# A change to a kernel

A Trainium2 kernel in raw Bass. Each change is traced through the code before it is run; then its result is given, and at the end why.

## The inputs

From the reference program:

~~~python
kernel_name = 'mk_metaformer_d4_conv_nhwc256_r4_f9f41d'
~~~

The reference program's inputs, by name, type and shape:

~~~text
x: float32 [2, 16, 16, 64]
L0_conv_in_proj_w: float32 [64, 256]
L0_conv_conv_w: float32 [128, 128, 3, 3]
L0_conv_conv_b: float32 [128]
L0_conv_xproj_w: float32 [192, 128]
L0_conv_dt_w: float32 [4, 128, 16]
L0_conv_dt_b: float32 [4, 128]
L0_conv_A_logs: float32 [4, 128, 16]
L0_conv_Ds: float32 [4, 128]
L0_conv_out_proj_w: float32 [128, 64]
L0_ffn_Wr: float32 [64, 8]
L0_ffn_br: float32 [8]
L0_ffn_ln_g: float32 [8, 64]
L0_ffn_ln_b: float32 [8, 64]
L0_ffn_W1: float32 [8, 64, 256]
L0_ffn_b1: float32 [8, 256]
L0_ffn_W2: float32 [8, 256, 64]
L0_ffn_b2: float32 [8, 64]
L1_conv_qkv_w: float32 [192, 64]
L1_conv_qkv_b: float32 [192]
L1_conv_proj_w: float32 [64, 64]
L1_conv_proj_b: float32 [64]
L1_conv_rpb: float32 [8, 13, 13]
L1_ffn_Wg: float32 [64, 8]
L1_ffn_bg: float32 [8]
L1_ffn_W1: float32 [8, 64, 256]
L1_ffn_b1: float32 [8, 256]
L1_ffn_W2: float32 [8, 256, 64]
L1_ffn_b2: float32 [8, 64]
L2_conv_W1: float32 [64, 16]
L2_conv_b1: float32 [16]
L2_conv_W2: float32 [16, 36]
L2_conv_b2: float32 [36]
L2_ffn_gate_w: float32 [64, 8]
L2_ffn_gate_b: float32 [8]
L2_ffn_w1: float32 [8, 64, 256]
L2_ffn_b1: float32 [8, 256]
L2_ffn_w2: float32 [8, 256, 64]
L2_ffn_b2: float32 [8, 64]
L3_conv_W: float32 [64, 64]
L3_ffn_gate_w: float32 [64, 16]
L3_ffn_gate_b: float32 [16]
L3_ffn_w1: float32 [16, 64, 128]
L3_ffn_w2: float32 [16, 64, 128]
L3_ffn_w3: float32 [16, 128, 64]
~~~

## The kernel

This version passes the check below. Parts that the changes do not touch are left out, as marked.

~~~python
from contextlib import ExitStack
import concourse.bass as bass
from concourse import mybir
import numpy as np
ALU = mybir.AluOpType
ACT = mybir.ActivationFunctionType
F32 = mybir.dt.float32
BF16 = mybir.dt.bfloat16
X_AXIS = mybir.AxisListType.X
P = 128
BATCH, SIDE, CH = 2, 16, 64
TOKENS = BATCH * SIDE * SIDE
TB = TOKENS // P
HALVES = P // CH
BANK = 512
BIG = 1.0e30
FLT_MAX = 3.4028234663852886e38
INNER, STATE, RANK, DIRS = 128, 16, 16, 4
# ... lines 19 to 25 left out
HC_SLOTS = 4
PAD = SIDE + 2
HEADS, HEAD_CH, WIN = 8, 8, 7
KEY_ROWS = 11
KEYS = KEY_ROWS * SIDE
# ... lines 31 to 37 stand in the diff
E_OF = [8, 8, 8, 16]
LN_OF_FFN = [1, 3, 5, 7]
EPS = [1e-6, 1e-5, 1e-6, 1e-5, 1e-6, 1e-5, 1e-6, 1e-5]
RING = 8
W1_CHUNKS = [(1, 0), (2, 0), (3, 0), (3, 2048)]
# ... lines 43 to 46 left out
def build(nc, d, out):
    ctx = ExitStack()
    with ctx:
        def sb(name, shape, dt=F32):
            return ctx.enter_context(nc.sbuf_tensor(name, shape, dt))
        def sem(name):
            return ctx.enter_context(nc.semaphore(name))
        ps = ctx.enter_context(nc.psum_tensor("ps", [P, 8, BANK], F32))
        def bank(i):
            return ps[:, i, :]
# ... lines 57 to 62 left out
        def k32(name):
            o, n = C32_AT[name]
            return c32[:, o:o + n]
# ... lines 66 to 68 left out
        ident, anti, stack_i = k32("ident"), k32("anti"), k32("stack_i")
        to_scan, anti_to_scan = k32("to_scan"), k32("anti_to_scan")
        state_sum = k32("state_sum").rearrange("p (m c) -> p m c", c=32)
        tap_sum = k32("tap_sum").rearrange("p (r c) -> p r c", c=CH)
        window = k32("window").rearrange("p (q k) -> p q k", k=KEYS)
        ident16, tri16, ones16 = k16("ident"), k16("tri"), k16("ones")
# ... lines 75 to 81 stand in the diff
        def col(name, i=0):
            o = COLS_AT[name][0] + i
            return cols[:, o:o + 1]
        def colv(name):
            o, n = COLS_AT[name]
            return cols[:, o:o + n]
        def row(name):
            o, n = ROWS_AT[name]
            return rows[:, o:o + n]
        x = sb("x", [P, 9, TB, CH])
        xn = sb("xn", [P, TB, HALVES * CH])
        xt = sb("xt", [P, TOKENS])
# ... lines 94 to 100 left out
        aexp = sb("aexp", [P, 64])
        aneg = sb("aneg", [P, 64])
        w_out = sb("w_out", [P, CH])
        idle = sb("idle", [P, 512], BF16)
        log_from, log_at = sb("log_from", [P, 1]), sb("log_at", [P, 1])
# ... lines 106 to 112 stand in the diff
        w_i1 = sb("w_i1", [P, INV_HID])
        w_i2 = sb("w_i2", [P, 5, P])
        w_pt = sb("w_pt", [P, CH])
        arena = sb("arena", [P, ARENA])
        def view(at, n):
            return arena[:, at:at + n]
# ... lines 119 to 135 left out
        z_ = [view(25088, 512)] + [sb(f"z_{k}", [P, 512])[:] for k in range(1, DIRS)]
        z1 = [view(30720, 512)] + [sb(f"z1_{k}", [P, 512])[:] for k in range(1, DIRS)]
        zmax = view(14848, 2048).rearrange("p (k l) -> p k l", k=DIRS)
        zmin = [view(16896, 512)] + [xn.rearrange("p t c -> p (t c)"), xt[:], sb("zmin_3", [P, 512])[:]]
# ... lines 140 to 146 left out
        w1_parts = {1: [view(o, 1024).bitcast(BF16) for o in (11264, 12288)],
                    2: [view(o, 1024).bitcast(BF16) for o in (13312, 14336)],
                    3: [view(o, 2048).bitcast(BF16) for o in (15360, 17408)]}
        stage = view(29320, 2048)
# ... lines 151 to 161 stand in the diff
        ih = view(23176, 512)
        prod = view(23688, 5 * 512).rearrange("p (r l) -> p r l", r=5)
        lg = sb("lg", [P, 64]); dl = sb("dl", [P, 64]); c1 = sb("c1", [P, 64]); oh1 = sb("oh1", [P, 64])
        d2 = sb("d2", [P, 64]); g2 = sb("g2", [P, 64]); c2 = sb("c2", [P, 64]); oh2 = sb("oh2", [P, 64])
        ex = sb("ex", [P, 64]); ww = sb("ww", [P, 64]); wr1 = sb("wr1", [P, 64]); wr2 = sb("wr2", [P, 64])
        m1 = sb("m1", [P, TB]); i1 = sb("i1", [P, TB]); m2 = sb("m2", [P, TB]); i2 = sb("i2", [P, TB])
        th = sb("th", [P, TB]); wa = sb("wa", [P, TB]); wc = sb("wc", [P, TB])
        oh16 = sb("oh16", [P, 32], BF16)
        wp = sb("wp", [P, TB, 48], BF16)
# ... lines 171 to 177 stand in the diff
        xt_padded, w_i2_padded = sem("xt_padded"), sem("w_i2_padded")
        xt_ps, xt_sb, resid = sem("xt_ps"), [sem("xt_sb_act"), sem("xt_sb_dve")], sem("resid")
        zeroed = sem("zeroed")
        zmax_ready, square_ready, log_at_ready = sem("zmax_ready"), sem("square_ready"), sem("log_at_ready")
        half_c1_set = sem("half_c1_set")
        prep_ps, fdt_ps, aexp_ready, aneg_ready = sem("prep_ps"), sem("fdt_ps"), sem("aexp_ready"), sem("aneg_ready")
        fdt_sb, bias_seen, w1_scaled = sem("fdt_sb"), sem("bias_seen"), sem("w1_scaled")
        xi_ps, z_ps, xp_ready, conv_ps, u0_ready = sem("xi_ps"), sem("z_ps"), sem("xp_ready"), sem("conv_ps"), sem("u0_ready")
        zs_ready = sem("zs_ready")
        rev_ps, u_ready, dts_ps, delta_ready = sem("rev_ps"), sem("u_ready"), sem("dts_ps"), sem("delta_ready")
        delta_u_ready, rest_ready = [sem("delta_u_dve"), sem("delta_u_pool")], sem("rest_ready")
        abs_ready, z_ready, log_ready, z1_ready = sem("abs_ready"), sem("z_ready"), sem("log_ready"), sem("z1_ready")
        w_staged, w_rest, w_split = sem("w_staged"), sem("w_rest"), sem("w_split")
        x_rest_ready, x_last_ready, x_twice = sem("x_rest_ready"), sem("x_last_ready"), sem("x_twice")
        zmin_ready, u_back_ready = sem("zmin_ready"), sem("u_back_ready")
        b1f_ready, hc_last = sem("b1f_ready"), sem("hc_last")
        lost_ready, log1p_ready, relu_ready = sem("lost_ready"), [sem("log1p_dve"), sem("log1p_pool")], sem("relu_ready")
        stacked = [sem("stacked0"), sem("stacked1")]
        bc_ps, bc_sb, diag_ready = sem("bc_ps"), sem("bc_sb"), sem("diag_ready")
        dspread, uspread, exp_done = sem("dspread"), sem("uspread"), sem("exp_done")
        mul_done, scan_done, hc_done, sum_done = sem("mul_done"), sem("scan_done"), sem("hc_done"), sem("sum_done")
        gated_ready, proj_ps = sem("gated_ready"), sem("proj_ps")
        logits, gap, gap_act, w_ready, wt_ps, wt_sb = (sem(n) for n in ("logits", "gap", "gap_act", "w_ready", "wt_ps", "wt_sb"))
        hid_ps, hid_ready, y_ready, wb_ps, wb_sb, comb = (sem(n) for n in ("hid_ps", "hid_ready", "y_ready", "wb_ps", "wb_sb", "comb"))
        acc_ready, out_ps, gate_ready = sem("acc_ready"), sem("out_ps"), sem("gate_ready")
        oh_ready, count_ps = sem("oh_ready"), sem("count_ps")
        bias_ready = sem("bias_ready")
        qk_ps, v_ps, q_sb, k_sb, v_sb = (sem(n) for n in ("qk_ps", "v_ps", "q_sb", "k_sb", "v_sb"))
        score, masked, negmax, prob, pt_ps, pt_sb, pv = (sem(n) for n in ("score", "masked", "negmax", "prob", "pt_ps", "pt_sb", "pv"))
        inverse, normed, apr_ps = (sem(n) for n in ("inverse", "normed", "apr_ps"))
        at_sb = [sem("at_sb_dve"), sem("at_sb_act")]
        ih_ps, ih_sb, pad_ready, wq_ps, prod_ready, inv_ps = (sem(n) for n in ("ih_ps", "ih_sb", "pad_ready", "wq_ps", "prod_ready", "inv_ps"))
        stored = sem("stored")
        block = ctx.enter_context(nc.Block())
        def high(v2d):
            return v2d.bitcast(BF16).rearrange("p (l two) -> p l two", two=2)[:, :, 1]
        def tiles(v, n=TB):
            return v.rearrange("p (t e) -> p t e", t=n)
        def spread_last(v, n):
# ... lines 217 to 231 stand in the diff
            return v.rearrange("p (b h w) -> p b h w", b=2, h=SIDE)
        def delta_u(eng, k):
            if k:
                eng.wait_ge(u_ready, 1)
                eng.wait_ge(u_back_ready, 2)
            eng.wait_ge(delta_ready, k + 1)
            eng.tensor_tensor(dd[:, k, 1], dd[:, k, 0], u[:, k], ALU.mult).then_inc(u_made(k)[0], 1)
        def u_made(k):
            return delta_u_ready[k // 2], k % 2 + 1
        def lost(eng, k):
            eng.wait_ge(z1_ready, k + 1)
            eng.tensor_tensor(z1[k], zmax[:, k], z1[k], ALU.subtract).then_inc(lost_ready, 1)
        def log1p(eng, k):
            on = int(k > 0)
            eng.wait_ge(lost_ready, k + 1)
            eng.wait_ge(log_ready, k + 1)
            eng.tensor_tensor(z1[k], z1[k], dd[:, k, 1], ALU.add).then_inc(log1p_ready[on], 1)
        pair_tiles = [[(2 * (i % 2) + s, (i % PAIRS_PER_DIR) // 2) for s in range(2)] for i in range(PAIRS)]
        @block.sync
        def _(sp):
            def get(name, dst, src):
                sp.dma_start(dst, src).then_inc(load[name], 16)
# ... lines 254 to 265 left out
            def stack(k):
                if k == 1:
                    sp.wait_ge(lost_ready, DIRS)
                    sp.wait_ge(log_ready, DIRS)
                if k >= 2:
                    sp.wait_ge(dspread, 2 * PAIRS_PER_DIR * (k - 1))
                    sp.wait_ge(uspread, PAIRS_PER_DIR * (k - 1))
                for part in range(PARTS):
                    if part == 0:
                        sp.wait_ge(*u_made(k))
                    else:
                        sp.wait_ge(rest_ready, 2 * k + part)
                    src = dd[:, k] if part == 0 else res[:, k % 2, part - 1]
                    sp.dma_start(stk[32 * part:32 * part + 32, k % 2], src).then_inc(stacked[k % 2], 16)
# ... lines 280 to 282 left out
            stack(0)
            get("w2_0", w2[0], d["w2_0"])
            get("rpb", bias[:], d["rpb"])
            stack(1)
            get("w_qk", w_qk[:], d["w_qk"])
            get("w_v", w_v[:], d["w_v"])
            get("w_pr", w_pr[:], d["w_pr"])
            stack(2)
# ... lines 291 to 294 left out
            stack(3)
# ... lines 296 to 307 left out
        def _(pool):
# ... lines 309 to 314 left out
            pool.memset(xt[:], 0.0).then_inc(xt_padded, 1)
            pool.memset(xp, 0.0).then_inc(zeroed, 1)
            pool.memset(da.rearrange("p b s (i l) -> p (b s i) l", l=SEQ)[:, :, 0:1], 0.0).then_inc(zeroed, 1)
            pool.memset(log_from[:], LOG_FROM).then_inc(zeroed, 1)
# ... lines 319 to 322 left out
            pool.memset(w1[0:CH, :], 0.0).then_inc(zeroed, 1)
# ... lines 324 to 328 left out
            for i in range(PAIRS - HC_ON_DVE):
# ... lines 330 to 338 left out
                pool.tensor_tensor(hc[:, i % HC_SLOTS], states[i % 4], c_all, ALU.mult).then_inc(hc_done, 1)
# ... lines 340 to 354 left out
            for q in range(2):
                outside = window[:, q].unsqueeze(1).to_broadcast([P, HEADS, KEYS])
                pool.tensor_tensor(bias[:, q], bias[:, q], outside, ALU.add).then_inc(bias_ready, 1)
# ... lines 358 to 360 left out
            pool.memset(view(22528, 2 * PAD * PAD), 0.0).then_inc(zeroed, 1)
            pool.memset(ih, 1.0).then_inc(zeroed, 1)
            pool.wait_ge(zeroed, 6)
            pool.memset(view(26248, 2048)[0:KEY_HALF], 0.0).then_inc(zeroed, 1)
            pool.wait_ge(zeroed, 7)
            for n in range(2, 8):
# ... lines 367 to 371 left out
                if n == 2:
                    for h in range(HEADS):
                        pool.wait_ge(inverse, h + 1)
                        w = pr[:, TB * (h % 4):TB * (h % 4) + TB]
                        pool.tensor_tensor(w, w, spread_last(rrec[:, TB * h:TB * h + TB], KEYS), ALU.mult).then_inc(normed, 1)
        @block.scalar
        def _(act):
            act.wait_ge(xt_padded, 1)
            def turned(n):
                m = P if n % 2 else CH
                act.wait_ge(xt_ps, 2 * n + 1)
                act.activation(xt[0:m, 0:SEQ], turn_bank(n, 0)[0:m, 0:SEQ], ACT.Copy).then_inc(xt_sb[0], 1)
                if n in (3, 5, 7):
                    act.activation(x_last[CH:P, 0:SEQ], turn_bank(n, 0)[CH:P, 0:SEQ], ACT.Copy).then_inc(x_twice, 1)
                    act.wait_ge(xt_sb[1], n + 1)
                    act.activation(x_last[CH:P, SEQ:], turn_bank(n, 1)[CH:P, 0:SEQ], ACT.Copy).then_inc(x_twice, 1)
# ... lines 388 to 393 left out
            act.activation(u[:, 0], bank(3), ACT.Silu, bias=col("conv_b")).then_inc(u0_ready, 1)
            act.preload_act_table_set("natural_log_exp_and_others")
            act.wait_ge(zeroed, 3)
            act.activation(log_at[:], log_from[:], ACT.Ln, bias=1.0).then_inc(log_at_ready, 1)
            def bc_copy(q):
# ... lines 399 to 401 left out
                act.activation(bc[:, q // 2, q % 2], bank(7), ACT.Copy).then_inc(bc_sb, 1)
            def log_of(k):
                act.wait_ge(zmax_ready, k + 1)
                act.activation(dd[:, k, 1], zmax[:, k], ACT.Ln, bias=1.0).then_inc(log_ready, 1)
            def square(k):
                act.wait_ge(zmin_ready, k + 1)
                act.activation(z_[k], zmin[k], ACT.Square, bias=half_c1[:]).then_inc(square_ready, 1)
            for k in range(DIRS):
                act.wait_ge(dts_ps, k + 1)
                act.activation(dd[:, k, 1], bank(k), ACT.Abs, bias=col("dt_b", k)).then_inc(abs_ready, 1)
                act.wait_ge(abs_ready, k + 1)
                act.activation(z_[k], dd[:, k, 1], ACT.Exp, scale=-1.0).then_inc(z_ready, 1)
                act.activation(dd[:, k, 0], bank(k), ACT.Relu, bias=col("dt_b", k)).then_inc(relu_ready, 1)
                if k == 0:
                    log_of(0)
                if k == 1:
# ... lines 418 to 421 left out
                    act.activation(aneg[:], aexp[:], ACT.Copy, scale=-1.0).then_inc(aneg_ready, 1)
            act.wait_ge(rev_ps, 1)
            act.activation(u[:, 1], bank(5), ACT.Copy).then_inc(u_back_ready, 1)
            act.activation(grid(u[:, 3]), columns_first(bank(5)), ACT.Copy).then_inc(u_back_ready, 1)
# ... lines 426 to 429 left out
            for i in range(PAIRS):
                k, ii = divmod(i, PAIRS_PER_DIR)
                if i == 0:
                    act.wait_ge(aneg_ready, 1)
                    act.wait_ge(zeroed, 2)
                if i >= 2:
                    act.wait_ge(scan_done, i - 1)
                for s, (g, m) in enumerate(pair_tiles[i]):
                    act.wait_ge(dspread, 2 * i + s + 1)
                    q = 16 * k + PER_GROUP * g + m
                    act.activation(da[:, i % 2, s].rearrange("p (b l) -> p b l", b=2)[:, :, 1:SEQ],
                                   bank(s).rearrange("p (b l) -> p b l", b=2)[:, :, 1:SEQ],
                                   ACT.Exp, scale=aneg[:, q:q + 1]).then_inc(exp_done, 1)
# ... lines 443 to 446 left out
            def weight_split(c, step):
                f, first = W1_CHUNKS[c]
                act.wait_ge(w_rest, 2 * c + step + 1)
                act.activation(w1_parts[f][step][:, first:first + 2048], high(stage), ACT.Copy).then_inc(w_split, 1)
            def experts(f, func):
                base, base_w = 16 * f, 4 * f
                for j in range(16):
# ... lines 454 to 458 left out
                    b1 = b1f[:, blk:blk + 1] if f == 0 else col(f"b1_{f}", blk)
                    act.activation(hid[:, j % RING], bank(1 + j % 4), func, bias=b1).then_inc(hid_ready, 1)
# ... lines 461 to 467 left out
                    if j == 2 and f < 2:
                        act.wait_ge(gap, f + 1)
                        act.activation(th[:], m2[:], ACT.Tanh, scale=-0.5).then_inc(gap_act, 1)
# ... lines 471 to 473 left out
            def weight_copy(base_w, p):
                act.wait_ge(wb_ps, base_w + p + 1)
                act.activation(wb[:, p], bank(7), ACT.Copy).then_inc(wb_sb, 1)
            act.wait_ge(bias_seen, 1)
            for e in range(8):
                o = w1[CH:P, 2 * e * P:(2 * e + 2) * P]
                last = act.activation(o, o, ACT.Copy, scale=col("ln_g", e)[CH:P])
            last.then_inc(w1_scaled, 1)
            act.preload_act_table(ACT.Gelu)
            turned(1)
            act.wait_ge(b1f_ready, 1)
# ... lines 485 to 495 stand in the diff
                    act.wait_ge(pt_ps, 2 * (h - 4) + 2)
# ... lines 497 to 506 stand in the diff
            experts(1, ACT.Gelu)
            act.preload_act_table(ACT.Exp)
            turned(4)
            act.wait_ge(zeroed, 6)
            act.wait_ge(xt_sb[0], 5)
            act.wait_ge(xt_sb[1], 5)
            act.activation(xpp[0:CH, :, 1:SIDE + 1, 1:SIDE + 1],
                           xt[0:CH].rearrange("p (b h w) -> p b h w", b=2, h=SIDE), ACT.Copy).then_inc(pad_ready, 1)
            act.wait_ge(ih_ps, 1)
            act.activation(ih[0:INV_HID], bank(1)[0:INV_HID], ACT.Identity,
                           bias=col("b_i1")[0:INV_HID]).then_inc(ih_sb, 1)
# ... lines 518 to 525 left out
            for j in range(16):
# ... lines 527 to 530 left out
                if j == 2:
                    act.wait_ge(gap, 4)
                    act.activation(th[:], m2[:], ACT.Tanh, scale=-0.5).then_inc(gap_act, 1)
# ... lines 534 to 538 left out
        def _(pe):
# ... lines 540 to 569 left out
            pe.matmul(bank(1), w_in[:, 0:INNER], xt[:], start=True, stop=True).then_inc(xi_ps, 1)
            pe.matmul(bank(2), w_in[:, INNER:], xt[:], start=True, stop=True).then_inc(z_ps, 1)
# ... lines 572 to 600 left out
            pe.wait_ge(zeroed, 4)
# ... lines 602 to 654 left out
            def experts(f):
# ... lines 656 to 671 left out
                def products(wanted):
                    for part in range(PARTS):
# ... lines 674 to 678 left out
                        for b, blk in wanted:
                            last = pe.matmul(bank(b), w1_parts[f][part // 2][:, blk * P:(blk + 1) * P],
                                             high((xt[:], x_rest, x_last)[part]), start=(part == 0), stop=(part == PARTS - 1),
                                             skip_group_check=True)
                            if part == PARTS - 1 and (f < 3 or blk >= 16):
                                last.then_inc(hid_ps, 1)
                def hidden(p):
# ... lines 686 to 691 left out
                    for q in range(per):
                        j = per * p + q
                        if f < 3:
# ... lines 695 to 699 left out
                            else:
                                pe.matmul(bank(1 + j % 4), w1[:, blk * P:(blk + 1) * P], xt[:], start=True, stop=True)\
# ... lines 702 to 706 left out
                def down(p, between=False):
# ... lines 708 to 711 left out
                    for q in range(per):
# ... lines 713 to 718 left out
                        last = pe.matmul(ps[o:o + CH, 5 + p % 2, :], w2[f][:, blk], hid[:, j % RING],
                                         start=(q < 2), stop=(q >= per - 2), skip_group_check=True)
# ... lines 721 to 752 left out
                for t in range(TB):
                    pe.matmul(bank(0)[:, t * CH:(t + 1) * CH], acc[:, t * P:(t + 1) * P], stack_i,
                              start=(t == 0), stop=False, skip_group_check=True)
                pe.wait_ge(comb, base_w + pairs)
                for t in range(TB):
                    last = pe.matmul(bank(0)[:, t * CH:(t + 1) * CH], tmp[:, (pairs - 1) % 2, t * P:(t + 1) * P], stack_i,
                                     start=False, stop=(t == TB - 1), skip_group_check=True)
                last.then_inc(out_ps, 1)
            experts(0)
# ... lines 762 to 787 stand in the diff
                    if h:
                        pe.wait_ge(pt_sb[g], h)
                    for w in range(2):
                        for kb in range(2):
                            o = (2 * w + kb) * P
# ... lines 793 to 821 stand in the diff
                    last = pe.matmul(bank(1)[:, t * CH:(t + 1) * CH], at[:, a, t * P:(t + 1) * P], w_pr[:, a],
                                     start=(a == 0 and t == 0), stop=(a == 1 and t == TB - 1), skip_group_check=True)
            last.then_inc(apr_ps, 1)
            experts(1)
# ... lines 826 to 828 left out
            pe.matmul(bank(1)[0:INV_HID], w_i1[:], xt[:], start=True, stop=True).then_inc(ih_ps, 1)
# ... lines 830 to 834 left out
            for r in range(5):
                pe.wait_ge(prod_ready, r + 1)
                m = P if r < 4 else CH
                for t in range(TB):
                    last = pe.matmul(bank(7)[:, t * CH:(t + 1) * CH], prod[0:m, r, t * P:(t + 1) * P], tap_sum[0:m, r],
                                     start=(r == 0 and t == 0), stop=(r == 4 and t == TB - 1), skip_group_check=True)
# ... lines 841 to 845 left out
            for t in range(TB):
                last = pe.matmul(bank(1)[:, t * CH:(t + 1) * CH], xt[:, t * P:(t + 1) * P], w_pt[:], start=True, stop=True)
# ... lines 848 to 850 left out
        def _(dve):
# ... lines 852 to 860 left out
            def norm(n):
                src = x[:, n]
# ... lines 863 to 866 left out
                for t in range(TB):
                    mark(dve.bn_stats(stats[:, t], src[:, t]))
# ... lines 869 to 872 left out
                if n == 1:
                    link(dve.tensor_scalar(ve[:, 0], mv[:, :, 1], EPS[n], None, ALU.add))
                    link(dve.reciprocal(sq[:], ve[:, 0]))
                    link(dve.tensor_tensor(sq[:], sq[:], mv[:, :, 1], ALU.mult))
                    dve.tensor_scalar(ve[:, 1], sq[:], EPS[1], None, ALU.add).then_inc(var_ready, 1)
                else:
                    dve.tensor_scalar(ve[:, 0], mv[:, :, 1], EPS[n], None, ALU.add).then_inc(var_ready, 1)
                dve.wait_ge(rstd_ready, n + 1)
                if n == 1:
                    link(dve.tensor_tensor(rstd[:, 1], rstd[:, 0], rstd[:, 1], ALU.mult))
                for t in range(TB):
                    w = 2 if n in (3, 5, 7) else 1
                    last = dve.tensor_scalar(xn[:, t, 0:w * CH].rearrange("p (w c) -> p w c", c=CH),
                                             src[:, t].unsqueeze(1).to_broadcast([P, w, CH]),
                                             mv[:, t, 0:1], rstd[:, 0, t:t + 1], ALU.subtract, ALU.mult)
                    if n == 1:
                        last = dve.tensor_scalar(xn[:, t, CH:P], src[:, t], mv[:, t, 0:1], rstd[:, 1, t:t + 1],
                                                 ALU.subtract, ALU.mult)
# ... lines 891 to 893 left out
                dve.tensor_copy(xt[0:m, SEQ:], turn_bank(n, 1)[0:m, 0:SEQ]).then_inc(xt_sb[1], 1)
            norm(0)
            dve.wait_ge(zeroed, 1)
# ... lines 897 to 912 left out
            def part(k, r):
# ... lines 914 to 919 left out
                src = (dd[:, k] if r == 0 else res[:, k % 2, 0]).rearrange("p v l -> p (v l)")
                dve.tensor_tensor(res[:, k % 2, r].rearrange("p v l -> p (v l)"), src, high(src), ALU.subtract)\
                   .then_inc(rest_ready, 1)
            def bounded(k):
                dve.wait_ge(z_ready, k + 1)
                dve.tensor_scalar(zmax[:, k], z_[k], LOG_FROM, None, ALU.max).then_inc(zmax_ready, 1)
                dve.tensor_scalar(zmin[k], z_[k], LOG_FROM, None, ALU.min).then_inc(zmin_ready, 1)
                dve.wait_ge(zmax_ready, k + 1)
                dve.tensor_scalar(z1[k], zmax[:, k], 1.0, -1.0, ALU.add, ALU.add).then_inc(z1_ready, 1)
# ... lines 929 to 939 left out
            def delta(k):
# ... lines 941 to 945 left out
                dve.scalar_tensor_tensor(out=dd[:, k, 0], in0=z_[k], scalar=LOG_C2, in1=z1[k],
                                         op0=ALU.mult, op1=ALU.add).then_inc(delta_ready, 1)
# ... lines 948 to 957 left out
            dve.tensor_tensor(b1f[:], bank(4)[:, 0:16], colv("b1_0"), ALU.add).then_inc(b1f_ready, 1)
            def times_b(i):
# ... lines 960 to 965 left out
                dve.tensor_tensor(states[i % 4], ps[:, 2 + 2 * (i % 2):4 + 2 * (i % 2), :], b_all, ALU.mult).then_inc(mul_done, 1)
            times_b(0)
            for i in range(PAIRS):
# ... lines 969 to 974 left out
                dve.tensor_tensor_scan(h,
                                       da[:, i % 2].rearrange("p s l -> p (s l)"),
                                       h,
                                       0.0, ALU.mult, ALU.add).then_inc(scan_done, 1)
# ... lines 979 to 992 left out
            for i in range(PAIRS - HC_ON_DVE, PAIRS):
                dve.wait_ge(scan_done, i + 1)
                dve.wait_ge(sum_done, (i - HC_SLOTS) // 2 + 1)
                dve.tensor_tensor(hc[:, i % HC_SLOTS], states[i % 4], c_all, ALU.mult).then_inc(hc_last, 1)
            dve.wait_ge(sum_done, PAIRS // 2)
            dve.wait_ge(zs_ready, 1)
            dve.tensor_tensor(gated, bank(6), zs, ALU.mult).then_inc(gated_ready, 1)
            def add(n, src, sem_, count):
# ... lines 1001 to 1004 left out
            def split_input(f):
                dve.wait_ge(xt_sb[0], LN_OF_FFN[f] + 1)
                dve.wait_ge(xt_sb[1], LN_OF_FFN[f] + 1)
                dve.tensor_tensor(x_rest, xt[:], high(xt[:]), ALU.subtract).then_inc(x_rest_ready, 1)
# ... lines 1009 to 1014 left out
            def router(f):
# ... lines 1016 to 1019 left out
                link(dve.tensor_tensor(lg[:, 0:n], bank(7)[:, 0:n], row(f"br_{f}"), ALU.add))
                link(dve.tensor_reduce(m1[:], tiles(lg[:, 0:n]), X_AXIS, ALU.max))
                link(dve.tensor_tensor(tiles(dl[:, 0:n]), tiles(lg[:, 0:n]), spread_last(m1[:], e_n), ALU.subtract))
                link(dve.scalar_tensor_tensor(out=c1[:, 0:n], in0=dl[:, 0:n], scalar=0.0, in1=rank_of[e_n],
                                              op0=ALU.is_ge, op1=ALU.mult))
# ... lines 1025 to 1030 left out
                if f == 2:
                    dve.sem_inc(gap, 1)
                    dve.wait_ge(gap_act, 3)
                    link(dve.tensor_reduce(m2[:], tiles(ex[:, 0:n]), X_AXIS, ALU.add))
                    link(dve.reciprocal(i2[:], m2[:]))
                    dve.wait_ge(count_ps, 1)
                    link(dve.scalar_tensor_tensor(out=c2[:, 0:n], in0=bank(0)[:, 0:n], scalar=float(CAPACITY), in1=oh1[:, 0:n],
                                                  op0=ALU.is_le, op1=ALU.mult))
                    link(dve.tensor_tensor(tiles(ww[:, 0:n]), tiles(c2[:, 0:n]), spread_last(i2[:], e_n), ALU.mult))
                else:
                    link(dve.scalar_tensor_tensor(out=d2[:, 0:n], in0=oh1[:, 0:n], scalar=-BIG, in1=dl[:, 0:n],
                                                  op0=ALU.mult, op1=ALU.add))
# ... lines 1043 to 1045 left out
                    link(dve.tensor_tensor(c2[:, 0:n], g2[:, 0:n], rank_of[e_n], ALU.mult))
# ... lines 1047 to 1050 left out
                    mark(dve.tensor_scalar(wa[:], th[:], 0.5, 0.5, ALU.mult, ALU.add))
                    link(dve.tensor_scalar(wc[:], th[:], -0.5, 0.5, ALU.mult, ALU.add))
                    mark(dve.tensor_tensor(tiles(wr1[:, 0:n]), tiles(oh1[:, 0:n]), spread_last(wa[:], e_n), ALU.mult))
                    link(dve.tensor_tensor(tiles(wr2[:, 0:n]), tiles(oh2[:, 0:n]), spread_last(wc[:], e_n), ALU.mult))
                    link(dve.tensor_tensor(ww[:, 0:n], wr1[:, 0:n], wr2[:, 0:n], ALU.add))
# ... lines 1056 to 1063 left out
            def combine(f, p):
# ... lines 1065 to 1068 left out
                b2 = col(f"b2_{f}", p) if f < 3 else 0.0
                dve.scalar_tensor_tensor(out=o, in0=bank(5 + p % 2), scalar=b2, in1=wb[:, p],
                                         op0=ALU.add, op1=ALU.mult).then_inc(comb, 1)
                if 0 < p < pairs - 1:
                    dve.wait_ge(comb, base_w + p + 1)
                    last = dve.tensor_tensor(acc, acc, tmp[:, p % 2], ALU.add)
# ... lines 1075 to 1078 left out
            def finish(f):
                n = LN_OF_FFN[f]
                if f < 2 or f == 3:
                    add(n, bank(0)[:, 0:TB * CH], out_ps, f + 1)
# ... lines 1083 to 1085 left out
                mark(dve.tensor_scalar(nan_a, y, FLT_MAX, 1.0e4, ALU.is_gt, ALU.mult))
                mark(dve.tensor_scalar(nan_b, y, -FLT_MAX, -1.0e4, ALU.is_lt, ALU.mult))
                link(dve.tensor_scalar(finite, y, 0.0, 0.0, ALU.mult, ALU.is_equal))
                link(dve.tensor_tensor(nan_a, nan_a, nan_b, ALU.add))
                link(dve.copy_predicated(nan_a, finite, y))
                dve.tensor_tensor(x[:, n + 1], x[:, n], nan_a.rearrange("p (t c) -> p t c", t=TB), ALU.add).then_inc(resid, 1)
            norm(1)
            router(0)
            for p in range(4):
# ... lines 1095 to 1110 stand in the diff
            dve.wait_ge(bias_ready, 2)
            def inverse_sums(h):
                dve.wait_ge(prob, TB * h + TB)
                dve.reciprocal(rrec[:, TB * h:TB * h + TB], rsum[:, TB * h:TB * h + TB]).then_inc(inverse, 1)
            for h in range(HEADS):
                for t in range(TB):
                    unit = TB * h + t
                    dve.wait_ge(score, unit // 2 + 1)
                    if unit >= 16:
                        dve.wait_ge(prob, unit - 15)
                    o = 256 * (unit % 2)
                    dve.tensor_tensor_reduce(sm[:, unit % 16], bank(1 + (unit // 2) % 4)[:, o:o + KEYS], bias[:, t % 2, h],
                                             1.0, -3.0e38, ALU.add, ALU.max, mx[:, unit:unit + 1]).then_inc(masked, 1)
                dve.wait_ge(masked, TB * h + TB)
                dve.tensor_scalar(nmx[:, TB * h:TB * h + TB], mx[:, TB * h:TB * h + TB], -1.0, None, ALU.mult)\
# ... lines 1126 to 1135 stand in the diff
            dve.wait_ge(apr_ps, 1)
            settle()
            dve.tensor_tensor(x[:, 3], xb, bank(1)[:, 0:256].rearrange("p (t c) -> p t c", t=TB), ALU.add).then_inc(resid, 1)
            norm(3)
# ... lines 1140 to 1147 left out
            dve.wait_ge(zeroed, 6)
            dve.tensor_copy(xpp[CH:P, :, 1:SIDE + 1, 0:SIDE],
                            xt[0:CH].rearrange("p (b h w) -> p b h w", b=2, h=SIDE)).then_inc(pad_ready, 1)
            dve.wait_ge(pad_ready, 2)
            for r, taps in enumerate(TAP_BLOCKS):
                dve.wait_ge(wq_ps, r + 1)
                whole = len(taps) == 2 and taps[1] == taps[0] + 1
                for half, tap in enumerate(taps[:1] if whole else taps):
                    dy, dx = divmod(tap, 3)
                    rows_ = slice(0, P) if whole else slice(CH * half, CH * half + CH)
                    dx -= half
                    last = dve.tensor_tensor(grid(prod[rows_, r]), grid(bank(2 + r)[rows_]),
                                             xpp[rows_, :, dy:dy + SIDE, dx:dx + SIDE], ALU.mult)
                last.then_inc(prod_ready, 1)
            add(4, bank(7)[:, 0:256], inv_ps, 1)
# ... lines 1163 to 1169 left out
            add(6, bank(1)[:, 0:256], proj_ps, 2)
            norm(7)
            split_input(3)
            def gate_mul(j):
# ... lines 1174 to 1176 left out
                dve.tensor_tensor(hid[:, j % RING], gate[:, j % 2], bank(gate_bank(j) + 1), ALU.mult).then_inc(hid_ready, 1)
# ... lines 1178 to 1184 left out
def _places(sizes):
    at, o = {}, 0
    for n, s in sizes:
        at[n] = (o, s)
# ... lines 1189 to 1199 stand in the diff
         "w_qk", "w_v", "w_pr", "w_i1", "w_i2", "w_pt"] + [f"{a}_{f}" for a in ("w1", "w2", "wr") for f in range(4)]
ARENA = 27136 + (HC_SLOTS + 2) * 1024
def scan_order():
    i = np.arange(INNER)
    return GROUPS * (i % 32) + i // 32
def tap_rows():
    rows = np.full((5, P), -1)
    for r, taps in enumerate(TAP_BLOCKS):
        for half, tap in enumerate(taps):
            rows[r, CH * half:CH * half + CH] = tap * CH + np.arange(CH)
    return rows
def constants():
    c = {n: np.zeros((P, s), np.float32) for n, (_, s) in C32_AT.items()}
    i = np.arange(P)
    c["ident"][:] = np.eye(P)
    c["anti"][:] = np.eye(P)[::-1]
    c["to_scan"][scan_order(), i] = 1
    c["anti_to_scan"][P - 1 - scan_order(), i] = 1
    c["stack_i"][:] = np.tile(np.eye(CH), (2, 1))
# ... lines 1219 to 1221 left out
    for r in range(5):
        ok = rows[r] >= 0
        c["tap_sum"][i[ok], r * CH + rows[r][ok] // TAPS] = 1
    start = np.clip(np.arange(SIDE) - WIN // 2, 0, SIDE - WIN)
    for q in range(2):
        qi, qj = 8 * q + i // SIDE, i % SIDE
        key = np.arange(KEYS)
        ki, kj = KEY_ROW0[q] + key // SIDE, key % SIDE
# ... lines 1230 to 1237 stand in the diff
    h["ident"][:] = np.eye(P)
    h["tri"][:] = np.triu(np.ones((P, P)))
    h["ones"][:] = 1
    for m in range(PER_GROUP):
# ... lines 1242 to 1251 left out
    return np.concatenate(list(c.values()), 1), np.concatenate(list(h.values()), 1).astype(mybir.dt.np(BF16))
def lay_out(a):
    def rows_to(w, n=P):
        return np.concatenate([w, np.zeros((n - w.shape[0], *w.shape[1:]), w.dtype)], 0)
# ... lines 1256 to 1259 left out
    o["w_in"] = rows_to(np.concatenate([w_in[:, :INNER], w_in[:, INNER:][:, scan_order()]], 1))
# ... lines 1261 to 1263 left out
    o["w_xdt"] = np.stack([xproj[half * (k // 2) + RANK * (k % 2):][:RANK] for k in range(DIRS)], 1)
    o["w_dt"] = a["L0_conv_dt_w"].transpose(2, 0, 1)
    o["w_bc"] = np.stack([np.stack([np.tile(xproj[half * (k // 2) + 2 * RANK + 2 * STATE * v + STATE * (k % 2):][:STATE].T, (1, TILE_CH))
# ... lines 1267 to 1273 left out
    o["w1_3"] = np.concatenate([a["L3_ffn_" + n].transpose(1, 0, 2).reshape(CH, -1) for n in ("w1", "w2")], 1)
    o["w2_3"] = a["L3_ffn_w3"].transpose(1, 0, 2)
    for f, n in enumerate(("L0_ffn_Wr", "L1_ffn_Wg", "L2_ffn_gate_w", "L3_ffn_gate_w")):
        o[f"wr_{f}"] = rows_to(a[n])
    i, key = np.arange(P)[:, None], np.arange(KEYS)
    o["rpb"] = np.zeros((P, 2, HEADS, KEYS), np.float32)
    for q in range(2):
        di = KEY_ROW0[q] + key // SIDE - (8 * q + i // SIDE) + WIN - 1
        dj = key % SIDE - i % SIDE + WIN - 1
        di, dj = np.broadcast_arrays(di, dj)
        near = (di >= 0) & (di < 2 * WIN - 1) & (dj >= 0) & (dj < 2 * WIN - 1)
# ... lines 1285 to 1291 stand in the diff
        o["w_pr"][32 * (h % 4):32 * (h % 4) + HEAD_CH, h // 4] = a["L1_conv_proj_w"].T[HEAD_CH * h:HEAD_CH * (h + 1)]
    o["w_i1"] = rows_to(a["L2_conv_W1"])
    w_i2 = np.concatenate([a["L2_conv_W2"], a["L2_conv_b2"][None]], 0)
    rows = tap_rows()
    of = np.where(rows < 0, 0, rows // (TAPS * CH // INV_GROUPS) * TAPS + rows % TAPS)
    o["w_i2"] = w_i2[:, of]
    o["w_pt"] = rows_to(a["L3_conv_W"])
    c = {n: np.zeros((P, s), np.float32) for n, (_, s) in COLS_AT.items()}
    c["conv_b"][:, 0] = a["L0_conv_conv_b"]
    c["dt_b"][:] = a["L0_conv_dt_b"].T
    c["ds"][:] = a["L0_conv_Ds"].T
    c["ds"][:, 1::2] = c["ds"][::-1, 1::2]
# ... lines 1304 to 1310 stand in the diff
    o["cols"] = np.concatenate(list(c.values()), 1)
    r = [np.tile(a[n], TB) for n in ("L0_ffn_br", "L1_ffn_bg", "L2_ffn_gate_b", "L3_ffn_gate_b")]
    o["rows"] = np.concatenate([*r, qkv_b[2 * CH:], a["L1_conv_proj_b"]])
    return {n: np.ascontiguousarray(v) for n, v in o.items()}
def kernel(**inputs):
    import concourse.bacc as bacc
    from concourse.bass_utils import run_bass_kernel_spmd
    arrays = lay_out({n: np.asarray(v) for n, v in inputs.items()})
# ... lines 1319 to 1325 left out
~~~

## The check

Each version is built for the chip and then run in the instruction-level simulator with its race detector on. The run must end, and the outputs must be finite and agree with the reference within bounds. A version can fail by a data race, a semaphore race, a deadlock, NaN or inf, wrong values, a read of memory that it has not written, or a refusal by the build. The simulator fills memory that was never written with NaN and refuses most reads of bytes that still belong to an earlier tile.

## Change 1, to the kernel above

~~~diff
--- before.py
+++ after.py
@@ -31,7 +31,6 @@
 KEY_HALF = KEYS // 2
 KEY_ROW0 = [0, 5]
 UNITS = TB * HEADS
-AHEAD = 3
 TAPS, INV_GROUPS, INV_HID = 9, 4, 16
 TAP_BLOCKS = [(0, 1), (4, 5), (6, 7), (3, 2), (8,)]
 CAPACITY = 80
@@ -75,7 +74,6 @@
         spread = k16("spread").rearrange("p (m c) -> p m c", c=P)
         spread_w = {8: k16("spread_w8").rearrange("p (m c) -> p m c", c=P),
                     16: k16("spread_w16").rearrange("p (m c) -> p m c", c=P)}
-        head_mask = k32("head_mask")
         rank_of = {8: k32("rank8"), 16: k32("rank16")}
         cols = sb("cols", [P, COLS_N])
         rows = sb("rows", [P, ROWS_N])
@@ -106,7 +104,7 @@
         half_c1 = sb("half_c1", [P, 1])
         wr = [sb(f"wr_{f}", [P, E_OF[f]]) for f in range(4)]
         b1f = sb("b1f", [P, 16])
-        w_qk = sb("w_qk", [P, 2, P])
+        w_qk = sb("w_qk", [P, 4, P])
         w_v = sb("w_v", [P, CH])
         w_pr = sb("w_pr", [P, 2, CH])
         bias = sb("bias", [P, 2, HEADS, KEYS])
@@ -151,11 +149,11 @@
         x_rest = view(31368, 512)
         x_last = view(31880, 512)
         w2 = [sb("w2_0", [P, 16, CH])[:]] + [view(19456 + 1024 * f, 1024).rearrange("p (b c) -> p b c", c=CH) for f in range(3)]
-        qf, kf = view(0, 512), view(512, 512)
-        qz = view(1024, 4096).rearrange("p (h l) -> p h l", h=HEADS)
+        qf = view(0, 1024).rearrange("p (a l) -> p a l", a=2)
+        kf = view(1024, 1024).rearrange("p (a l) -> p a l", a=2)
         sm = view(5120, 16 * KEYS).rearrange("p (r k) -> p r k", r=16)
         pr = view(7936, 16 * KEYS).rearrange("p (r k) -> p r k", r=16)
-        pt = view(23688, 4 * 512)[0:KEY_HALF].rearrange("p (r l) -> p r l", r=4)
+        pt = [view(o, 1024)[0:KEY_HALF].rearrange("p (g l) -> p g l", g=2) for o in (2048, 3072, 4096, 23688)]
         vz = view(26248, 2048)[0:KEY_HALF].rearrange("p (u h c) -> p u h c", u=8, h=HEADS)
         at = view(28296, 1024).rearrange("p (a l) -> p a l", a=2)
         xpp = view(22528, 2 * PAD * PAD).rearrange("p (b h w) -> p b h w", b=2, h=PAD)
@@ -171,7 +169,7 @@
         wt = view(10752, 256).bitcast(BF16)[0:48]
         nan_a = view(11008, 256)
         nan_b, finite = view(23688, 256), view(23944, 256).bitcast(mybir.dt.uint32)
-        mx = sb("mx", [P, UNITS]); nmx = sb("nmx", [P, UNITS]); rsum = sb("rsum", [P, UNITS]); rrec = sb("rrec", [P, UNITS])
+        mx, nmx, rsum, rrec = (z_[1][:, UNITS * n:UNITS * n + UNITS] for n in range(4))
         load = {n: sem("l_" + n) for n in LOADS}
         dve_step, pool_step = sem("dve_step"), sem("pool_step")
         var_ready, rstd_ready, ln_ready = sem("var_ready"), sem("rstd_ready"), sem("ln_ready")
@@ -217,15 +215,14 @@
             return v.unsqueeze(2).to_broadcast([v.shape[0], v.shape[1], n])
         def probs_copy(eng, h, g):
             eng.wait_ge(pt_ps, 2 * h + g + 1)
-            if h >= 2:
-                eng.wait_ge(pv, h - 1)
-            src, dst = bank(5 + g)[0:KEY_HALF], pt[:, 2 * (h % 2) + g]
+            if h >= 4:
+                eng.wait_ge(pv, (h - 4) // 2 + 1)
+            src, dst = bank(5 + g)[0:KEY_HALF], pt[h % 4][:, g]
             if g == 0:
                 eng.activation(dst, src, ACT.Copy).then_inc(pt_sb[0], 1)
             else:
                 eng.tensor_copy(dst, src).then_inc(pt_sb[1], 1)
         pt_sb = [sem("pt_sb_act"), sem("pt_sb_dve")]
-        qz_ready = [sem("qz_ready_dve"), sem("qz_ready_act")]
         def columns_first(v):
             return v.rearrange("p (b h w) -> p b w h", b=2, h=SIDE)
         def grid(v):
@@ -485,11 +482,9 @@
             experts(0, ACT.Gelu)
             act.preload_act_table(ACT.Exp)
             turned(2)
-            act.wait_ge(qk_ps, 1)
-            act.activation(qf, bank(1), ACT.Identity, bias=col("q_b")).then_inc(q_sb, 1)
-            act.wait_ge(q_sb, 1)
-            for h in range(1, HEADS, 2):
-                act.activation(qz[:, h], qf, ACT.Copy, scale=head_mask[:, h:h + 1]).then_inc(qz_ready[1], 1)
+            for a in range(2):
+                act.wait_ge(qk_ps, (2, 4)[a])
+                act.activation(kf[:, a], bank((7, 0)[a]), ACT.Identity, bias=col("k_b", a)).then_inc(k_sb, 1)
             for h in range(HEADS):
                 act.wait_ge(negmax, h + 1)
                 if h >= 4:
@@ -497,10 +492,11 @@
                 for unit in range(TB * h, TB * h + TB):
                     act.activation(pr[:, unit % 16], sm[:, unit % 16], ACT.Exp, bias=nmx[:, unit:unit + 1],
                                    accum_out=rsum[:, unit:unit + 1]).then_inc(prob, 1)
-                if h >= 1:
-                    probs_copy(act, h - 1, 0)
+                if h >= 2:
+                    probs_copy(act, h - 2, 0)
+            probs_copy(act, HEADS - 2, 0)
             probs_copy(act, HEADS - 1, 0)
-            act.wait_ge(pv, 8)
+            act.wait_ge(pv, 4)
             act.activation(at[:, 1], bank(7), ACT.Copy).then_inc(at_sb[1], 1)
             act.preload_act_table(ACT.Gelu)
             turned(3)
@@ -762,26 +758,30 @@
             got("w_qk", "w_v", "w_pr")
             turn(2)
             turned(2)
-            for a in range(2):
-                pe.matmul(bank(1 + a), w_qk[:, a], xt[:], start=True, stop=True).then_inc(qk_ps, 1)
+            pe.matmul(bank(0), w_qk[:, 0], xt[:], start=True, stop=True).then_inc(qk_ps, 1)
+            pe.matmul(bank(7), w_qk[:, 2], xt[:], start=True, stop=True).then_inc(qk_ps, 1)
+            pe.matmul(bank(6), w_qk[:, 1], xt[:], start=True, stop=True).then_inc(qk_ps, 1)
             for t in range(TB):
                 for kb in range(2):
                     k0 = (t // 2) * SEQ + KEY_ROW0[t % 2] * SIDE + kb * KEY_HALF
                     last = pe.matmul(bank(5)[0:KEY_HALF, (2 * t + kb) * CH:(2 * t + kb + 1) * CH],
                                      xt[:, k0:k0 + KEY_HALF], w_v[:], start=True, stop=True)
             last.then_inc(v_ps, 1)
-            def scores(h):
-                pe.wait_ge(qz_ready[h % 2], h // 2 + 1)
-                if h >= 2:
-                    pe.wait_ge(masked, TB * (h - 2) + TB)
+            def head_rows(h):
+                return slice(32 * (h % 4), 32 * (h % 4) + HEAD_CH), h // 4
+            def scores(m):
                 for t in range(TB):
-                    unit = TB * h + t
+                    if m and t % 2 == 0:
+                        pe.wait_ge(masked, 2 * TB * (m - 1) + TB + t + 2)
                     k0 = (t // 2) * SEQ + KEY_ROW0[t % 2] * SIDE
-                    o = 256 * (unit % 2)
-                    last = pe.matmul(bank(1 + (unit // 2) % 4)[:, o:o + KEYS], qz[:, h, t * P:(t + 1) * P],
-                                     kf[:, k0:k0 + KEYS], start=True, stop=True)
-                    if t % 2:
-                        last.then_inc(score, 1)
+                    for h in (2 * m, 2 * m + 1):
+                        unit = TB * h + t
+                        o = 256 * (unit % 2)
+                        r, a = head_rows(h)
+                        last = pe.matmul(bank(1 + (unit // 2) % 4)[:, o:o + KEYS], qf[r, a, t * P:(t + 1) * P],
+                                         kf[r, a, k0:k0 + KEYS], start=True, stop=True)
+                        if t % 2:
+                            last.then_inc(score, 1)
             def probs_turn(h):
                 pe.wait_ge(normed, h + 1)
                 for g in range(2):
@@ -793,29 +793,35 @@
                             last = pe.transpose(bank(5 + g)[0:KEY_HALF, o:o + P],
                                                 pr[:, (TB * h + 2 * g + w) % 16, kb * KEY_HALF:(kb + 1) * KEY_HALF], ident)
                     last.then_inc(pt_ps, 1)
-            def values(h):
-                o = 32 * (h % 4)
+            def values(m):
                 for g in range(2):
-                    pe.wait_ge(pt_sb[g], h + 1)
+                    pe.wait_ge(pt_sb[g], 2 * m + 2)
                     for w in range(2):
                         t = 2 * g + w
                         for kb in range(2):
-                            last = pe.matmul(ps[o:o + 32, 7 * (h // 4), t * P:(t + 1) * P],
-                                             vz[:, 2 * t + kb, h], pt[:, 2 * (h % 2) + g, (2 * w + kb) * P:(2 * w + kb + 1) * P],
-                                             start=(kb == 0), stop=(kb == 1))
+                            for h in (2 * m, 2 * m + 1):
+                                o = 32 * (h % 4)
+                                last = pe.matmul(ps[o:o + 32, 7 * (h // 4), t * P:(t + 1) * P],
+                                                 vz[:, 2 * t + kb, h], pt[h % 4][:, g, (2 * w + kb) * P:(2 * w + kb + 1) * P],
+                                                 start=(kb == 0), stop=(kb == 1), skip_group_check=True)
                 last.then_inc(pv, 1)
             pe.wait_ge(q_sb, 1)
             pe.wait_ge(k_sb, 1)
-            for h in range(AHEAD):
-                scores(h)
+            scores(0)
+            pe.matmul(bank(0), w_qk[:, 3], xt[:], start=True, stop=True).then_inc(qk_ps, 1)
+            scores(1)
             pe.wait_ge(v_sb, 1)
-            for h in range(HEADS):
-                if h + AHEAD < HEADS:
-                    scores(h + AHEAD)
-                probs_turn(h)
-                if h:
-                    values(h - 1)
-            values(HEADS - 1)
+            pe.wait_ge(q_sb, 2)
+            pe.wait_ge(k_sb, 2)
+            for m in range(HEADS // 2):
+                if m:
+                    if m + 1 < HEADS // 2:
+                        scores(m + 1)
+                probs_turn(2 * m)
+                probs_turn(2 * m + 1)
+                if m:
+                    values(m - 1)
+            values(HEADS // 2 - 1)
             for a in range(2):
                 pe.wait_ge(at_sb[a], 1)
                 for t in range(TB):
@@ -1095,16 +1101,17 @@
                 combine(0, p)
             finish(0)
             norm(2)
-            dve.wait_ge(qk_ps, 2)
-            dve.tensor_scalar(kf, bank(2), col("k_b"), None, ALU.add).then_inc(k_sb, 1)
-            dve.wait_ge(q_sb, 1)
-            for h in range(0, HEADS, 2):
-                dve.tensor_scalar(qz[:, h], qf, head_mask[:, h:h + 1], None, ALU.mult).then_inc(qz_ready[0], 1)
-            dve.wait_ge(v_ps, 1)
-            v_b = row("v_b")[0:KEY_HALF].unsqueeze(1).to_broadcast([KEY_HALF, 8, CH])
-            dve.wait_ge(zeroed, 7)
-            dve.tensor_tensor(vz[:, :, :, 0:HEAD_CH], bank(5)[0:KEY_HALF].rearrange("p (u h c) -> p u h c", u=8, h=HEADS),
-                              v_b.rearrange("p u (h c) -> p u h c", h=HEADS), ALU.add).then_inc(v_sb, 1)
+            def queries(a):
+                dve.wait_ge(qk_ps, (1, 3)[a])
+                dve.tensor_scalar(qf[:, a], bank((0, 6)[a]), col("q_b", a), float(HEAD_CH) ** -0.5, ALU.add, ALU.mult)\
+                   .then_inc(q_sb, 1)
+            def values_biased():
+                dve.wait_ge(v_ps, 1)
+                v_b = row("v_b")[0:KEY_HALF].unsqueeze(1).to_broadcast([KEY_HALF, 8, CH])
+                dve.wait_ge(zeroed, 7)
+                dve.tensor_tensor(vz[:, :, :, 0:HEAD_CH], bank(5)[0:KEY_HALF].rearrange("p (u h c) -> p u h c", u=8, h=HEADS),
+                                  v_b.rearrange("p u (h c) -> p u h c", h=HEADS), ALU.add).then_inc(v_sb, 1)
+            queries(0)
             pr_b = row("pr_b").unsqueeze(1).to_broadcast([P, TB, CH])
             xb = nan_a.rearrange("p (t c) -> p t c", t=TB)
             mark(dve.tensor_tensor(xb, x[:, 2], pr_b, ALU.add))
@@ -1126,10 +1133,13 @@
                    .then_inc(negmax, 1)
                 if h >= 1:
                     inverse_sums(h - 1)
+                if h == 0:
+                    values_biased()
+                    queries(1)
                 if h >= 2:
                     probs_copy(dve, h - 2, 1)
             inverse_sums(HEADS - 1)
-            dve.wait_ge(pv, 4)
+            dve.wait_ge(pv, 2)
             dve.tensor_copy(at[:, 0], bank(0)).then_inc(at_sb[0], 1)
             probs_copy(dve, HEADS - 2, 1)
             probs_copy(dve, HEADS - 1, 1)
@@ -1189,11 +1199,11 @@
         o += s
     return at, o
 C32_AT, C32_COLS = _places([("ident", P), ("anti", P), ("to_scan", P), ("anti_to_scan", P), ("stack_i", CH), ("state_sum", PER_GROUP * 32),
-                            ("tap_sum", 5 * CH), ("window", 2 * KEYS), ("head_mask", HEADS), ("rank8", TB * 8), ("rank16", TB * 16)])
+                            ("tap_sum", 5 * CH), ("window", 2 * KEYS), ("rank8", TB * 8), ("rank16", TB * 16)])
 C16_AT, C16_COLS = _places([("ident", P), ("tri", P), ("ones", P), ("spread", PER_GROUP * P),
                             ("spread_w8", 4 * P), ("spread_w16", 8 * P)])
 COLS_AT, COLS_N = _places([("conv_b", 1), ("dt_b", 4), ("ds", 4), ("b1_0", 16), ("b1_1", 16), ("b1_2", 16),
-                           ("b2_0", 4), ("b2_1", 4), ("b2_2", 4), ("q_b", 1), ("k_b", 1), ("b_i1", 1),
+                           ("b2_0", 4), ("b2_1", 4), ("b2_2", 4), ("q_b", 2), ("k_b", 2), ("b_i1", 1),
                            ("ln_g", 8), ("ln_b", 8)])
 ROWS_AT, ROWS_N = _places([("br_0", 32), ("br_1", 32), ("br_2", 32), ("br_3", 64), ("v_b", CH), ("pr_b", CH)])
 LOADS = ["x", "c32", "c16", "cols", "rows", "w_in", "alog", "w_xdt", "w_dt", "w_conv", "w_bc", "w_out", "rpb",
@@ -1230,8 +1240,6 @@
         inside = ((ki[None] >= start[qi][:, None]) & (ki[None] < start[qi][:, None] + WIN)
                   & (kj[None] >= start[qj][:, None]) & (kj[None] < start[qj][:, None] + WIN))
         c["window"][:, q * KEYS:(q + 1) * KEYS] = np.where(inside, 0.0, -BIG)
-    for h in range(HEADS):
-        c["head_mask"][HEAD_CH * h:HEAD_CH * (h + 1), h] = float(HEAD_CH) ** -0.5
     c["rank8"][:] = np.tile(8 - np.arange(8), TB)
     c["rank16"][:] = np.tile(16 - np.arange(16), TB)
     h = {n: np.zeros((P, s), np.float32) for n, (_, s) in C16_AT.items()}
@@ -1285,7 +1293,13 @@
         token, at = np.nonzero(near)
         o["rpb"][token, q, :, at] = a["L1_conv_rpb"][:, di[near], dj[near]].T
     qkv, qkv_b = a["L1_conv_qkv_w"], a["L1_conv_qkv_b"]
-    o["w_qk"] = rows_to(np.stack([np.tile(qkv[CH * w:CH * (w + 1)].T, (1, 2)) for w in range(2)], 1))
+    o["w_qk"] = np.zeros((P, 4, P), np.float32)
+    head_bias = np.zeros((4, P), np.float32)
+    for w in range(2):
+        for h in range(HEADS):
+            at, of = slice(32 * (h % 4), 32 * (h % 4) + HEAD_CH), slice(CH * w + HEAD_CH * h, CH * w + HEAD_CH * (h + 1))
+            o["w_qk"][:CH, 2 * w + h // 4, at] = qkv[of].T
+            head_bias[2 * w + h // 4, at] = qkv_b[of]
     o["w_v"] = rows_to(qkv[2 * CH:].T)
     o["w_pr"] = np.zeros((P, 2, CH), np.float32)
     for h in range(HEADS):
@@ -1304,7 +1318,7 @@
     for f, n in enumerate(("L0_ffn_b1", "L1_ffn_b1", "L2_ffn_b1")):
         c[f"b1_{f}"][:] = a[n].reshape(16, P).T
         c[f"b2_{f}"][:] = a[n[:-1] + "2"].reshape(4, P).T
-    c["q_b"][:, 0], c["k_b"][:, 0] = np.tile(qkv_b[0:CH], 2), np.tile(qkv_b[CH:2 * CH], 2)
+    c["q_b"][:], c["k_b"][:] = head_bias[0:2].T, head_bias[2:4].T
     c["b_i1"][:INV_HID, 0] = a["L2_conv_b1"]
     c["ln_g"][CH:] = a["L0_ffn_ln_g"].T
     c["ln_b"][CH:] = a["L0_ffn_ln_b"].T
~~~

### Trace

1. The diff, hunk by hunk.
 - `AHEAD` and `head_mask` go.
 - `w_qk` grows from [P,2,P] to [P,4,P].
 - `qf`, `kf` become two 512-column halves at 0..1024 and 1024..2048. `qz` goes. `pt` becomes four views at 2048, 3072, 4096 and 23688.
 - `mx`, `nmx`, `rsum`, `rrec` move into `z_[1]`.
 - `probs_copy` uses `pt[h % 4]` and `pv` counted per pair. `qz_ready` goes.
 - Scalar: writes `kf[:, a]` from banks 7 and 0, and copies probabilities two heads late.
 - Tensor: four projection matmuls, and `scores(m)` and `values(m)` over head pairs.
 - Vector: `queries(a)`, `values_biased()`, and a smaller `pv` wait.
 - Host tables: `q_b`, `k_b`, `w_qk` laid out by head quadrant.

2. Do the projection counts match? `qk_ps` is incremented for bank 0 (1), bank 7 (2), bank 6 (3), then bank 0 again (4). Scalar waits `(2, 4)[a]` for banks 7 and 0; Vector waits `(1, 3)[a]` for banks 0 and 6. Each count names its bank. The second write to bank 0 follows `pe.wait_ge(q_sb, 1)`, so `queries(0)` has read it. This closes.

3. Space and layout. The views 2048..5120 end where `sm` starts (5120), and `qf`/`kf` fill 0..2048. `pt[3]` spans 23688..24712, below `vz` at 26248. UNITS is 32, so the four statistics fill columns 0..127 of the 512-column `z_1`, which its L0 convolution has left by then. No overlap is found.

4. Are the new operands legal? `qf[r, a, ...]` and `kf[r, a, ...]` start at partitions 0, 32, 64 or 96 and cover 8 rows, the row-tile starts in the Trainium skill's tensor-engine page. The host puts head h's weights and bias at `32 * (h % 4)` of half `h // 4`, matching `head_rows`. The scale moves into `queries` as `float(HEAD_CH) ** -0.5` after the bias add. Values agree.

5. Different row tiles of one tiling mode must not write one PSUM bank and quadrant together. In `scores(0)` head 0 has units 0..3 in banks 1, 1, 2, 2 and head 1 has units 4..7 in banks 3, 3, 4, 4. Adjacent matmuls alternate 1, 3, 1, 3, 2, 4, 2, 4. The two row tiles use different banks, so this closes.

6. Which matmul now gives which `score` value? The loop is `for t in range(TB)` outside `for h in (2 * m, 2 * m + 1)`, and `if t % 2: last.then_inc(score, 1)`. For m=0:
 - t=0: units 0 and 4, no increment.
 - t=1: unit 1 gives score 1, unit 5 gives score 2.
 - t=2: units 2 and 6, no increment.
 - t=3: unit 3 gives score 3, unit 7 gives score 4.

7. What does the reader wait for? These lines of the Vector loop are unchanged: `for h in range(HEADS)`, `for t in range(TB)`, `dve.wait_ge(score, unit // 2 + 1)`. Units 0 and 1 wait for 1, which is right. Units 2 and 3 wait for 2. Score 2 is unit 5 in bank 3; units 2 and 3 in bank 2 are complete only at score 3. Thus `bank(1 + (unit // 2) % 4)` for unit 2 is bank 2, read with nothing showing that its matmul has run.

8. Does another wait cover unit 2? `if unit >= 16` excludes it. Earlier waits on Vector are `qk_ps` 1 and `bias_ready` 2, both unrelated to the score matmul at t=2. `dve.wait_ge(masked, TB * h + TB)` follows the reads and is Vector's own. On the Tensor side `scores(0)` has no wait between t=1 and t=3. The PSUM page says matmuls start and complete in program order, but this orders units 1, 5, 2, 6 among themselves, not unit 2 against Vector after score 2. The pair is unordered.

9. Does it recur? For m=1: t=1 gives units 9 (5) and 13 (6), t=3 gives 11 (7) and 15 (8). Units 10 and 11 wait for 6 and have no proof before 7. For m=3, units 26 and 27 wait for 14, while unit 27 gives 15. Units 4 and 5 wait for 3 and were complete at 2; units 6 and 7 wait for 4 and are right. So the third and fourth units of each even head are exposed.

10. Bank reuse in the other direction: `masked` at `2 * TB * (m - 1) + TB + t + 2` is 6 and 8 for m=1. At 6, units 0..5 are read, so banks 1 and 3 are free; at 8, banks 2 and 4 are free. For m=3 the counts are 22 and 24. This closes.

11. Is there a deadlock first? `scores(1)` needs `masked` 8, for which Vector needs scores 1..4, already issued. `values_biased` and `queries(1)` run in Vector's h=0, after projections issued before `scores(0)`. Scalar's wait for `qk_ps` 4 is met by the matmul after `scores(0)`, without any need of `prob`. `probs_turn(1)` needs `normed` 2, which gpsimd gives after `inverse` 2 from Vector's h=2, fed by `scores(1)`. At m=2, `scores(3)` needs `masked` 22, in Vector's h=5, fed by `scores(2)`. At the tail Vector waits `pv` 2 before copying head 6, and `values(1)` is issued at m=2 ahead of those turns. No cycle.

12. `values(m)` writes heads 2m and 2m+1 into different 32-partition quadrants, so the interleaved starts clear separate zero regions. `pt_sb` 2m+2 covers both heads' copies, and `pv` at `(h - 4) // 2 + 1` guards reuse of `pt[h % 4]`. Banks 0, 5, 6 and 7 are released by `k_sb` 2, `v_sb` 1, `q_sb` 2 and `k_sb` 1. These close.

13. The finding is step 7: pairing the heads permuted the meaning of `score`, while the Vector wait still assumes unit order. The fault is first met at unit 2: Tensor writing bank 2 against Vector reading it, unordered and possibly a bank collision. Stale finite scores, hence wrong values, could follow, but the missing order is present on every schedule and comes first. The forecast is a data race.

Verdict before the run: it fails with a data race (chance of passing: 3 in 100).

### Result

The version failed with a data race.

~~~text
PsumBankConflict: PSUM bank conflict (core 0): DVE READ(ps) and the earlier PE WRITE(ps) both use PSUM bank 2, partitions 0-31, and nothing orders them: the earlier instruction is PE instruction #391 and engine DVE is only synchronized with PE instructions through #388.
Prior Instruction I-1522 :  PE Matmult out=[dt.float32@ps_set+1280:[[4096, 128], [1, 176]]] in=[dt.float32@arena_set+1360:[[33280, 8], [1, 176]], dt.float32@arena_set+384:[[33280, 8], [1, 128]]] start_tensor_calc=True stop_tensor_calc=True tile_size=(32, 128) tile_position=(0, 0)  update:S[score]++1
Current Instruction I-2930 : DVE TENSOR_TENSOR_REDUCE_ADD_MAX wait:S[score]>=2 out=[dt.float32@arena_set+5472:[[33280, 128], [1, 176]], dt.float32@z_1_set+2:[[512, 128], [1, 1]]] in=[dt.float32@ps_set+1024:[[4096, 128], [1, 176]], dt.float32@bias_set:[[2816, 128], [1, 176]], -300000000000000000000000000000000000000, 1] isa_opcode=174 verify=True op_name=TENSOR_TENSOR_REDUCE_ADD_MAX rd1_en=True subdim=0 shape=CustomDveShape.TTSS imm2=0.0 row=1 perf_max=0 stateful=False 
~~~

## Trying a fix

Step 7 found it: the read at `ps_set+1024` is unit 2 in bank 2, waiting for score 2, which proves only #388 (unit 5). #391 at `ps_set+1280` is unit 3 and gives score 3. The wait must follow the paired issue order.

~~~diff
--- before.py
+++ after.py
@@ -1123,5 +1123,5 @@
                 for t in range(TB):
                     unit = TB * h + t
-                    dve.wait_ge(score, unit // 2 + 1)
+                    dve.wait_ge(score, TB * (h // 2) + 2 * (t // 2) + h % 2 + 1)
                     if unit >= 16:
                         dve.wait_ge(prob, unit - 15)
~~~

Each pair of heads gives four counts. The even head now waits for 4m+1 and 4m+3, the odd head for 4m+2 and 4m+4, each naming the matmul that closes the bank it reads. The largest count stays 16, and every count is issued before Tensor needs the matching `masked`, so no new cycle appears. The pairing stays. The remaining risk is a later fault the first hid, in the moved views or left-out lines. Chance of passing: 84 in 100.

The patched version passed the check.

The run confirms that the new wait orders the reads in the simulator; the patched version was not run on a chip. The patch cures the fault: each wait is the count of the matmul that completes the pair being read. It gives up no part of the change, and no other printed line waits on `score`. No run tested the moved statistics, the `pt` views or the projection order alone.

## Why change 1 failed

By the PSUM page of the Trainium skill, a TensorE write and a VectorE read of one bank and quadrant must be ordered; on the chip an overlap raises `PSUM_COLLISION`, and readers mostly get wrong data. Unit 2 might also be read before its matmul lands. Before the change `scores(h)` ran one head at a time, so increments came in unit order and the old wait was right.

The trace in hindsight. The forecast of a data race was right. Steps 6 and 7 decided it, by setting the table of increments against the unchanged wait, and recounting gives the values in step 9. Step 7 argues from unit 2's own write, while the message names the later write to the same bank; the missing order is the same.

Step 3's claim that `z_1` is free rests on left-out lines. The patched version keeps that layout, the row tiles of step 5 and the waits of steps 10 to 12, and its pass settles these doubts for the simulator only.

To carry over. When a producer loop is reordered or interleaved while it signals through one counting semaphore, tabulate which item causes each count and compare it with every consumer's wait formula, including those the change does not touch.
